# A change to a kernel

A Trainium2 kernel in Tile for eight cores. Each change is traced through the code before it is run; then its result is given, and at the end why.

## The inputs

From the reference program:

~~~python
kernel_name = 'mk_hybrid_d1_jaxref_r4_dce767'
_drawn_inputs = setup_float32
def setup_float32(seed: int=0):
    np.random.seed(seed)
    _w = jnp.asarray
    def _L0_attn_a_setup():
        import jax, jax.numpy as jnp
        import numpy as np
        B, L, D, H = (8, 1024, 256, 16)
        DK = D // H
        key = jax.random.key(0)
        x = jax.random.normal(key, (B, L, D), dtype=jnp.float32)
        return {'x': x}
    _L0_attn_a_in = _L0_attn_a_setup()
    def _L0_attn_b_setup():
        import jax, jax.numpy as jnp
        import numpy as np
        import math
        B, T, C = (4, 512, 256)
        H, DQK, DV = (16, 64, 64)
        key = jax.random.key(0)
        k1, k2, k3, k4, k5 = jax.random.split(key, 5)
        x_q = jax.random.normal(k1, (B, T, C), dtype=jnp.float32)
        w_q = jax.random.normal(k2, (H, DQK, C), dtype=jnp.float32) / math.sqrt(C)
        w_k = jax.random.normal(k3, (H, DQK, C), dtype=jnp.float32) / math.sqrt(C)
        w_v = jax.random.normal(k4, (H, DV, C), dtype=jnp.float32) / math.sqrt(C)
        w_o = jax.random.normal(k5, (DV * H, C), dtype=jnp.float32) / math.sqrt(C)
        return {'x_q': x_q, 'w_q': w_q, 'w_k': w_k, 'w_v': w_v, 'w_o': w_o}
    _L0_attn_b_in = _L0_attn_b_setup()
    def _L0_ffn_setup():
        import jax, jax.numpy as jnp
        import numpy as np
        NUM_EXPERTS = 8
        EXPERT_CAPACITY = 2.0
        DIM = 256
        HIDDEN_DIM = 1024
        key = jax.random.key(0)
        k_x, k_g, k_w1, k_w2 = jax.random.split(key, 4)
        n, t, d, f, e = (8, 256, DIM, HIDDEN_DIM, NUM_EXPERTS)
        x = jax.random.normal(k_x, (n, t, d), dtype=jnp.float32)
        gate_w = jax.random.normal(k_g, (e, d), dtype=jnp.float32) * 0.02
        w1 = jax.random.normal(k_w1, (e, d, f), dtype=jnp.float32) * 0.02
        w2 = jax.random.normal(k_w2, (e, f, d), dtype=jnp.float32) * 0.02
        return {'x': x, 'gate_w': gate_w, 'w1': w1, 'w2': w2}
    _L0_ffn_in = _L0_ffn_setup()
    _d = {'L0_attn_a_x': _L0_attn_a_in['x'], 'L0_attn_b_w_q': _L0_attn_b_in['w_q'], 'L0_attn_b_w_k': _L0_attn_b_in['w_k'], 'L0_attn_b_w_v': _L0_attn_b_in['w_v'], 'L0_attn_b_w_o': _L0_attn_b_in['w_o'], 'L0_ffn_gate_w': _L0_ffn_in['gate_w'], 'L0_ffn_w1': _L0_ffn_in['w1'], 'L0_ffn_w2': _L0_ffn_in['w2']}
    _x0 = _d['L0_attn_a_x']
    _d['L0_attn_a_x'] = jax.random.normal(jax.random.fold_in(jax.random.key(0), 1), (4, 1024, 256), dtype=_x0.dtype)
    del _x0
    return _d
def setup_float32(seed=0):
    import zlib
    import numpy as np
    out = dict(_drawn_inputs(seed))
    spreads = {}
    factors = {}
    for name, (base, spread) in spreads.items():
        noise = np.random.default_rng([zlib.crc32(name.encode()), seed]).standard_normal(out[name].shape)
        drawn = base * np.exp(spread * noise) if base else spread * noise
        out[name] = jnp.asarray(drawn.astype(out[name].dtype))
    for name, factor in factors.items():
        out[name] = (out[name] * factor).astype(out[name].dtype)
    return out
def setup_inputs():
    return {k: jnp.asarray(v).astype(jnp.bfloat16) for k, v in setup_float32(0).items()}
~~~

## The kernel

This version passes the check below.

~~~python
import numpy as np
from concourse import bass, mybir, masks
import concourse.tile as tile
from concourse.libnrt import (
    PhysicalAddress,
    get_dma_mask_from_physical,
    logical_to_physical_core_id,
)
F32 = mybir.dt.float32
BF16 = mybir.dt.bfloat16
I32 = mybir.dt.int32
ALU = mybir.AluOpType
ACTF = mybir.ActivationFunctionType
AX = mybir.AxisListType
POOL = mybir.EngineType.Pool
PI = float(np.pi)
GROUPS = [list(range(8))]
K = 256
NT = 8
NG = 16
ROUNDS = 5
def input_shard_spec():
    b = ("core_a", "core_b")
    return {
        "L0_attn_a_x": (b, None, None),
        "L0_attn_b_w_q": ("hbm", None, None),
        "L0_attn_b_w_k": ("hbm", None, None),
        "L0_attn_b_w_v": ("hbm", None, None),
        "L0_attn_b_w_o": ("hbm", None),
        "L0_ffn_w1": ("hbm", None, None),
        "L0_ffn_w2": ("hbm", None, None),
    }
def phys_of(logical, node_id_4):
    return logical_to_physical_core_id(logical, node_id_4 & 1, trn_type="TRN2")
class Kern:
    def __init__(self, tc, ins, outs):
        self.tc, self.nc, self.ins, self.out = tc, tc.nc, ins, outs[0]
    def send(self, transfers_of, dsts, srcs, count):
        tc = self.tc
        with tc.collective(replica_groups=GROUPS, shared_outs=dsts, sems=1, alternate_barrier_sems=True) as cc:
            for arm in tc.SwitchCoreId([POOL], n=256):
                lg = arm.logical
                rank, first = lg % 8, lg - lg % 8
                me = arm.pa.phys
                todo = transfers_of(rank)
                per = 16 // max(1, len(todo))
                taken, out = 0, []
                for to, dst, src in todo:
                    ph = phys_of(first + to, arm.node_id_4)
                    free = get_dma_mask_from_physical(me, ph) & ~taken
                    mine = [e for e in range(16) if free >> e & 1][:per]
                    m = sum(1 << e for e in mine)
                    taken |= m
                    pa = PhysicalAddress.from_phys(ph)
                    out.append(
                        bass.RemoteDMATransfer(
                            dma_engine_mask=m,
                            srcs=[src],
                            dsts=[bass.Dst(dst, rid=pa.rid, pnc=pa.pnc, write_sem=cc.sems[0].sem)],
                            alu_op=bass.HOSTGEN_ALU_COPY,
                        )
                    )
                if out:
                    cc.remote_dma_fused(out)
                n = count(rank) if callable(count) else 0
                if n:
                    cc.wait_inc(cc.sems[0], n, acquire=dsts)
            if not callable(count):
                cc.wait_inc(cc.sems[0], count, acquire=dsts)
    def rsqrt(self, out, var, n):
        nc = self.nc
        v = self.sm.tile([128, n], F32, name="rs_v")
        y = self.sm.tile([128, n], F32, name="rs_y")
        t = self.sm.tile([128, n], F32, name="rs_t")
        ib = self.sm.tile([128, n], I32, name="rs_i")
        nc.vector.tensor_scalar(out=v[:], in0=var, scalar1=1e-5, scalar2=None, op0=ALU.add)
        nc.vector.tensor_scalar(
            out=ib[:], in0=v[:].bitcast(I32), scalar1=-0.5, scalar2=float(0x5F3759DF),
            op0=ALU.mult, op1=ALU.add,
        )
        cur = ib[:].bitcast(F32)
        for it in range(3):
            nc.vector.tensor_tensor(out=t[:], in0=cur, in1=cur, op=ALU.mult)
            nc.vector.scalar_tensor_tensor(out=t[:], in0=t[:], scalar=-0.5, in1=v[:], op0=ALU.mult, op1=ALU.mult)
            dst = out if it == 2 else y[:]
            nc.vector.scalar_tensor_tensor(out=dst, in0=t[:], scalar=1.5, in1=cur, op0=ALU.add, op1=ALU.mult)
            cur = y[:]
    def layernorm(self, x, name):
        nc = self.nc
        st = self.sm.tile([128, NT, 6], F32, name="ln_st")
        mv = self.sm.tile([128, NT, 2], F32, name="ln_mv")
        rstd = self.sm.tile([128, NT], F32, name="ln_rstd")
        xn = self.act.tile([128, NT, 256], BF16, name=name, tag="xn")
        for b in range(NT):
            nc.vector.bn_stats(out=st[:, b, :], in_=x[:, b, :])
        for b in range(NT):
            nc.vector.bn_aggr(out=mv[:, b, :], in_=st[:, b, :])
        self.rsqrt(rstd[:], mv[:, :, 1], NT)
        for b in range(NT):
            nc.vector.tensor_scalar(
                out=xn[:, b, :], in0=x[:, b, :], scalar1=mv[:, b, 0:1], scalar2=rstd[:, b : b + 1],
                op0=ALU.subtract, op1=ALU.mult,
            )
        return xn
    def ps1(self, name, dtype=F32, shape=None):
        return self.psum.tile(shape or ([128, 512] if dtype == F32 else [128, 1024]), dtype, name=name, tag="one", bufs=4)
    def ps2(self, name, shape):
        return self.psum.tile(shape, F32, name=name, tag="two", bufs=2)
    def transposed(self, xn):
        nc = self.nc
        xt = self.act.tile([128, 2, 1024], BF16, name="xt", tag="xt")
        for c in range(2):
            ps = self.ps1("ps_xt", BF16)
            for b in range(NT):
                nc.tensor.transpose(ps[:, b * 128 : b * 128 + 128], xn[:, b, c * 128 : c * 128 + 128], self.ident[:])
            (nc.vector.tensor_copy if c == 0 else nc.scalar.copy)(xt[:, c, :], ps[:])
        return xt
    def setup(self):
        nc, ins = self.nc, self.ins
        cp = self.const
        self.x = cp.tile([128, NT, 256], BF16, name="x")
        xv = ins["L0_attn_a_x"][0, :, :].rearrange("(b p) d -> p b d", p=128)
        nc.sync.dma_start(out=self.x[:, 0:4, :], in_=xv[:, 0:4, :])
        nc.scalar.dma_start(out=self.x[:, 4:8, :], in_=xv[:, 4:8, :])
        self.pid_sp = nc.sync.partition_id()
        half_sp = nc.sync.snap(self.pid_sp % 2)
        self.half_dve = nc.vector.snap(nc.vector.partition_id() % 2)
        self.xo = cp.tile([128, 4, 256], BF16, name="xo")
        nc.sync.dma_start(out=self.xo[:], in_=xv[:, bass.ds(half_sp * 4, 4), :])
        gw = ins["L0_ffn_gate_w"]
        self.gw = cp.tile([8, 256], BF16, name="gw")
        nc.sync.dma_start(out=self.gw[0:4, :], in_=gw[bass.ds(half_sp * 4, 4), :])
        nc.sync.dma_start(out=self.gw[4:8, :], in_=gw[bass.ds(4 - half_sp * 4, 4), :])
        self.ident = cp.tile([128, 128], BF16, name="ident")
        masks.make_identity(nc, self.ident[:])
        self.ones = cp.tile([128, 128], BF16, name="ones")
        nc.vector.memset(self.ones[:], 1.0)
        self.upper = cp.tile([128, 128], BF16, name="upper")
        nc.gpsimd.affine_select(
            out=self.upper[:], in_=self.ones[:], compare_op=ALU.is_ge, fill=0.0, base=0,
            pattern=[[1, 128]], channel_multiplier=-1,
        )
        it = cp.tile([128, 256], I32, name="iota_i")
        nc.gpsimd.iota(it[:], pattern=[[1, 256]], base=0, channel_multiplier=0)
        self.iota = cp.tile([128, 256], BF16, name="iota")
        nc.vector.tensor_copy(self.iota[:], it[:])
        self.gfrac = cp.tile([128, ROUNDS, 4, NG], F32, name="gfrac")
        for r in range(ROUNDS):
            nc.vector.tensor_scalar(
                out=self.gfrac[:, r], in0=it[:, 0:NG].unsqueeze(1).to_broadcast([128, 4, NG]),
                scalar1=float(NG) ** -(r + 1), scalar2=None, op0=ALU.mult,
            )
        self.gT = cp.tile([128, 2, 8], BF16, name="gT")
        ps = self.ps1("ps_g", BF16)
        for c in range(2):
            nc.tensor.transpose(ps[:, c * 8 : c * 8 + 8], self.gw[:, c * 128 : c * 128 + 128], self.ident[0:8, 0:8])
        nc.vector.tensor_copy(self.gT[:], ps[:, 0:16].rearrange("p (c e) -> p c e", c=2))
    def load_weights(self, after):
        nc, ins, cp = self.nc, self.ins, self.const
        self.wraw = self.act.tile([128, 3, 4, 256], BF16, name="wraw", tag="P")
        self.wo = cp.tile([128, 4, 256], BF16, name="wo")
        self.w1 = cp.tile([128, 4, 2, 1024], BF16, name="w1")
        self.w2 = cp.tile([128, 4, 8, 256], BF16, name="w2")
        q = nc.sync
        def load(dst, first, src):
            nc.gpsimd.tensor_copy(first, after)
            q.dma_start(out=dst, in_=src)
        for i, n in enumerate(("q", "k", "v")):
            load(
                self.wraw[:, i], self.wraw[:, i, 0, 0:1],
                ins["L0_attn_b_w_" + n].rearrange("h d c -> (h d) c").rearrange("(a p) c -> p a c", p=128),
            )
        for e in range(4):
            load(self.w1[:, e], self.w1[:, e, 0, 0:1], ins["L0_ffn_w1"][e, :, :].rearrange("(k p) f -> p k f", p=128))
            load(self.w2[:, e], self.w2[:, e, 0, 0:1], ins["L0_ffn_w2"][e, :, :].rearrange("(k p) f -> p k f", p=128))
        load(self.wo[:], self.wo[:, 0, 0:1], ins["L0_attn_b_w_o"].rearrange("(a p) c -> p a c", p=128))
    def transpose_weights(self):
        nc, cp = self.nc, self.const
        self.wT = cp.tile([128, 3, 2, 512], BF16, name="wT")
        for i in range(3):
            ps = self.ps1("ps_w", BF16)
            for c in range(2):
                for a in range(4):
                    nc.tensor.transpose(
                        ps[:, c * 512 + a * 128 : c * 512 + a * 128 + 128],
                        self.wraw[:, i, a, c * 128 : c * 128 + 128], self.ident[:],
                    )
            nc.scalar.copy(self.wT[:, i].rearrange("p c f -> p (c f)"), ps[:])
    def stage_a(self):
        nc, tc = self.nc, self.tc
        xn = self.layernorm(self.x, "xn_a")
        mp = self.sm.tile([128, 4, 16], F32, name="mp")
        nc.vector.tensor_reduce(
            out=mp[:], in_=xn[:, bass.ds(self.half_dve * 4, 4), :].rearrange("p b (h k) -> p b k h", k=16),
            axis=AX.X, op=ALU.add,
        )
        mall = self.const.tile([128, 8, 64], F32, name="mall")
        with tc.collective(replica_groups=GROUPS, shared_outs=[mall[:]], sems=1) as cc:
            inc = cc.remote_dma_broadcast_einops(
                mall[:], mp[:].rearrange("p b k -> p (b k)"), remote_sem=cc.sems[0], repeat="R p f -> S p R f"
            )
            cc.wait_inc(cc.sems[0], inc, acquire=[mall[:]])
        self.load_weights(mall[:, 0, 0:1])
        mv = mall[:].rearrange("p (b h) f -> p b h f", b=4)
        m2 = self.sm.tile([128, 2, 2, 64], F32, name="m2")
        nc.vector.tensor_tensor(out=m2[:], in0=mv[:, 0:2], in1=mv[:, 2:4], op=ALU.add)
        m1 = self.sm.tile([128, 2, 64], F32, name="m1")
        nc.vector.tensor_tensor(out=m1[:], in0=m2[:, 0], in1=m2[:, 1], op=ALU.add)
        mb = self.sm.tile([128, 128], BF16, name="mb")
        nc.vector.tensor_scalar(out=mb[:], in0=m1[:].rearrange("p h f -> p (h f)"), scalar1=1.0 / 64, scalar2=None, op0=ALU.mult)
        mo = self.sm.tile([128, 64], BF16, name="mo")
        nc.vector.tensor_copy(mo[:], mb[:, bass.ds(self.half_dve * 64, 64)])
        mT = self.act.tile([16, 12, 128], BF16, name="mT")
        for q in range(2):
            n = 8 if q == 0 else 4
            src = mb if q == 0 else mo
            ps = self.ps1("ps_m", BF16)
            for b in range(n):
                nc.tensor.transpose(ps[0:16, b * 128 : b * 128 + 128], src[:, b * 16 : b * 16 + 16], self.ident[:])
            nc.vector.tensor_copy(
                mT[:, q * 8 : q * 8 + n, :].rearrange("k b t -> k (b t)"), ps[0:16, 0 : n * 128]
            )
        ab = self.act.tile([128, 4, 1024], BF16, name="ab", tag="b8a")
        s2 = self.act.tile([128, 4, 1024], BF16, name="s2", tag="b8b")
        nmx = self.sm.tile([128, 4], F32, name="nmx")
        for i in range(4):
            ps = self.ps2("ps_ang", [128, 1024])
            for h in range(2):
                nc.tensor.matmul(
                    ps[:, h * 512 : h * 512 + 512], lhsT=mT[:, 8 + i, :],
                    rhs=mT[:, h * 4 : h * 4 + 4, :].rearrange("k b t -> k (b t)"), start=True, stop=True,
                )
            nc.vector.tensor_scalar(out=ab[:, i, :], in0=ps[:], scalar1=PI, scalar2=-PI, op0=ALU.min, op1=ALU.max)
        for i in range(4):
            nc.scalar.activation(out=ab[:, i, :], in_=ab[:, i, :], func=ACTF.Sin, scale=0.5)
        for i in range(4):
            nc.vector.tensor_tensor(out=s2[:, i, :], in0=ab[:, i, :], in1=ab[:, i, :], op=ALU.mult)
            nc.vector.tensor_reduce(out=nmx[:, i : i + 1], in_=s2[:, i, :], axis=AX.X, op=ALU.max, negate=True)
        es = self.sm.tile([128, 4], F32, name="es")
        ri = self.sm.tile([128, 4], F32, name="ri")
        eT = self.act.tile([128, 8, 512], BF16, name="eT", tag="b8c")
        for i in range(4):
            nc.scalar.activation(
                out=ab[:, i, :], in_=s2[:, i, :], func=ACTF.Exp, bias=nmx[:, i : i + 1], accum_out=es[:, i : i + 1]
            )
        nc.vector.reciprocal(ri[:], es[:])
        x1o = self.act.tile([128, 4, 256], BF16, name="x1o")
        for i in range(4):
            ps = self.ps1("ps_eT", BF16)
            for j in range(NT):
                nc.tensor.transpose(ps[:, j * 128 : j * 128 + 128], ab[:, i, j * 128 : j * 128 + 128], self.ident[:])
            (nc.vector.tensor_copy if i % 2 else nc.scalar.copy)(
                eT[:, :, i * 128 : i * 128 + 128], ps[:].rearrange("p (j t) -> p j t", j=8)
            )
            po = self.ps1("ps_o")
            for j in range(NT):
                nc.tensor.matmul(
                    po[:, 0:256], lhsT=eT[:, j, i * 128 : i * 128 + 128], rhs=xn[:, j, :], start=j == 0, stop=j == NT - 1
                )
            nc.vector.scalar_tensor_tensor(
                out=x1o[:, i, :], in0=po[:, 0:256], scalar=ri[:, i : i + 1], in1=self.xo[:, i, :], op0=ALU.mult, op1=ALU.add
            )
        self.transpose_weights()
        x1 = self.act.tile([128, NT, 256], BF16, name="x1")
        def plan(rank):
            h = rank % 2
            dst = x1[:, h * 4 : h * 4 + 4, :]
            return [(rank, dst, x1o[:]), (rank ^ 1, dst, x1o[:])]
        self.send(plan, [x1[:]], [x1o[:]], 16)
        return x1
    def ffn(self, xr, lay, chunk_done=None):
        nc = self.nc
        xn = self.layernorm(xr, "xn_f%d" % lay)
        xt = self.transposed(xn)
        ps = self.ps1("ps_sc")
        for b in range(NT):
            for c in range(2):
                nc.tensor.matmul(
                    ps[:, b * 8 : b * 8 + 8], lhsT=xt[:, c, b * 128 : b * 128 + 128], rhs=self.gT[:, c, :],
                    start=c == 0, stop=c == 1,
                )
        sc = ps[:, 0:64].rearrange("p (b e) -> p b e", e=8)
        mx = self.sm.tile([128, NT], F32, name="g_mx")
        d = self.sm.tile([128, NT, 8], F32, name="g_d")
        sm = self.sm.tile([128, NT], F32, name="g_sm")
        p = self.sm.tile([128, NT, 4], F32, name="g_p")
        nc.vector.tensor_reduce(out=mx[:], in_=sc, axis=AX.X, op=ALU.max)
        nc.vector.tensor_tensor(out=d[:], in0=sc, in1=mx[:].unsqueeze(2).to_broadcast([128, NT, 8]), op=ALU.subtract)
        nc.scalar.activation(out=d[:], in_=d[:], func=ACTF.Exp)
        nc.vector.tensor_reduce(out=sm[:], in_=d[:], axis=AX.X, op=ALU.add)
        nc.vector.reciprocal(sm[:], sm[:])
        nc.vector.tensor_tensor(
            out=p[:], in0=d[:, :, 0:4], in1=sm[:].unsqueeze(2).to_broadcast([128, NT, 4]), op=ALU.mult
        )
        lo = self.sm.tile([128, 4], F32, name="s_lo")
        thr = self.sm.tile([128, 4, NG], F32, name="s_thr")
        tmp = self.sm.tile([128, 4, NG], F32, name="s_tmp")
        mk = self.sm.tile([128, NT, 4, NG], BF16, name="s_mk")
        pbc = p[:].unsqueeze(3).to_broadcast([128, NT, 4, NG])
        def count(thr_ap):
            for h in range(1):
                nc.vector.tensor_tensor(
                    out=mk[:].rearrange("p b e k -> p b (e k)").rearrange("p b (e k) -> p b e k", e=4),
                    in0=pbc, in1=thr_ap.unsqueeze(1).to_broadcast([128, NT, 4, NG]), op=ALU.is_ge,
                )
            pc = self.ps1("ps_cnt")
            for b in range(NT):
                nc.tensor.matmul(
                    pc[:, 0:64], lhsT=self.ones[:], rhs=mk[:, b].rearrange("p e k -> p (e k)"),
                    start=b == 0, stop=b == NT - 1,
                )
            return pc[:, 0:64].rearrange("p (e k) -> p e k", k=NG)
        for r in range(ROUNDS):
            if r:
                nc.vector.tensor_tensor(
                    out=thr[:], in0=self.gfrac[:, r], in1=lo[:].unsqueeze(2).to_broadcast([128, 4, NG]), op=ALU.add
                )
            th = thr[:] if r else self.gfrac[:, 0]
            cnt = count(th)
            nc.vector.scalar_tensor_tensor(out=tmp[:], in0=cnt, scalar=K - 0.5, in1=th, op0=ALU.is_ge, op1=ALU.mult)
            nc.vector.tensor_reduce(out=lo[:], in_=tmp[:], axis=AX.X, op=ALU.max)
        hi = self.sm.tile([128, 4], F32, name="s_hi")
        nc.vector.tensor_scalar(out=hi[:], in0=lo[:], scalar1=float(NG) ** -ROUNDS, scalar2=None, op0=ALU.add)
        m8 = self.sm.tile([128, NT, 8], BF16, name="s_m8")
        bc = lambda a: a.unsqueeze(1).to_broadcast([128, NT, 4])
        nc.vector.tensor_tensor(out=m8[:, :, 0:4], in0=p[:], in1=bc(hi[:]), op=ALU.is_ge)
        nc.vector.tensor_tensor(out=m8[:, :, 4:8], in0=p[:], in1=bc(lo[:]), op=ALU.is_ge)
        nc.vector.tensor_tensor(out=m8[:, :, 4:8], in0=m8[:, :, 4:8], in1=m8[:, :, 0:4], op=ALU.subtract)
        pcs = self.ps1("ps_cs")
        m8f = m8[:].rearrange("p b e -> p (b e)")
        nc.tensor.matmul(pcs[:, 0:64], lhsT=self.upper[:], rhs=m8f, start=True, stop=False, skip_group_check=True)
        for s in range(1, NT):
            nc.tensor.matmul(
                pcs[:, s * 8 : 64], lhsT=self.ones[:], rhs=m8f[:, 0 : 64 - s * 8], start=False, stop=s == NT - 1,
                skip_group_check=True,
            )
        png = self.ps1("ps_ng")
        for b in range(NT):
            nc.tensor.matmul(png[:, 0:4], lhsT=self.ones[:], rhs=m8[:, b, 0:4], start=b == 0, stop=b == NT - 1)
        R = self.sm.tile([128, 4], F32, name="s_R")
        nc.vector.tensor_scalar(out=R[:], in0=png[:, 0:4], scalar1=-1.0, scalar2=float(K), op0=ALU.mult, op1=ALU.add)
        cs = pcs[:, 0:64].rearrange("p (b e) -> p b e", e=8)
        sl = self.sm.tile([128, NT, 4], F32, name="s_sl")
        kp = self.sm.tile([128, NT, 4], F32, name="s_kp")
        nc.vector.tensor_tensor(out=sl[:], in0=cs[:, :, 4:8], in1=bc(R[:]), op=ALU.min)
        nc.vector.tensor_tensor(out=sl[:], in0=sl[:], in1=cs[:, :, 0:4], op=ALU.add)
        nc.vector.tensor_tensor(out=kp[:], in0=cs[:, :, 4:8], in1=bc(R[:]), op=ALU.is_le)
        nc.vector.tensor_tensor(out=kp[:], in0=kp[:], in1=m8[:, :, 4:8], op=ALU.mult)
        nc.vector.tensor_tensor(out=kp[:], in0=kp[:], in1=m8[:, :, 0:4], op=ALU.add)
        nc.vector.tensor_tensor(out=sl[:], in0=sl[:], in1=kp[:], op=ALU.mult)
        nc.vector.tensor_scalar(out=sl[:], in0=sl[:], scalar1=-1.0, scalar2=None, op0=ALU.add)
        P = self.act.tile([128, NT, 4, K], BF16, name="P", tag="P")
        for b in range(NT):
            for e in range(4):
                nc.vector.tensor_scalar(
                    out=P[:, b, e, :], in0=self.iota[:], scalar1=sl[:, b, e : e + 1], scalar2=None, op0=ALU.is_equal
                )
        xin = self.act.tile([128, 2, 4, K], BF16, name="xin", tag="xin")
        for ep in range(2):
            for c in range(2):
                ps = self.ps1("ps_gx")
                for b in range(NT):
                    nc.tensor.matmul(
                        ps[:], lhsT=xn[:, b, c * 128 : c * 128 + 128],
                        rhs=P[:, b, ep * 2 : ep * 2 + 2, :].rearrange("p e s -> p (e s)"), start=b == 0, stop=b == NT - 1,
                    )
                (nc.vector.tensor_copy if c else nc.scalar.copy)(
                    xin[:, c, ep * 2 : ep * 2 + 2, :].rearrange("p e s -> p (e s)"), ps[:]
                )
        G = self.act.tile([128, NT, 4, K], BF16, name="G", tag="G")
        for e in range(4):
            for b in range(NT):
                nc.vector.tensor_scalar(
                    out=G[:, b, e, :], in0=self.iota[:], scalar1=sl[:, b, e : e + 1], scalar2=p[:, b, e : e + 1],
                    op0=ALU.is_equal, op1=ALU.mult,
                )
        GT = self.act.tile([128, 4, 2, 1024], BF16, name="GT", tag="GT")
        h2 = self.act.tile([128, 4, 2, 256], BF16, name="h2", tag="h2")
        for e in range(4):
            hT = self.act.tile([128, 8, K], BF16, name="hT", tag="hT", bufs=2)
            for f2 in range(4):
                ps = self.ps1("ps_h")
                for f in (2 * f2, 2 * f2 + 1):
                    for c in range(2):
                        nc.tensor.matmul(
                            ps[:, (f % 2) * K : (f % 2) * K + K], lhsT=self.w1[:, e, c, f * 128 : f * 128 + 128],
                            rhs=xin[:, c, e, :], start=c == 0, stop=c == 1,
                        )
                nc.scalar.activation(
                    out=hT[:, 2 * f2 : 2 * f2 + 2, :].rearrange("p f s -> p (f s)"), in_=ps[:], func=ACTF.Gelu
                )
            ps = self.ps1("ps_h2")
            for s in range(2):
                for f in range(8):
                    nc.tensor.matmul(
                        ps[:, s * 256 : s * 256 + 256], lhsT=hT[:, f, s * 128 : s * 128 + 128], rhs=self.w2[:, e, f, :],
                        start=f == 0, stop=f == 7,
                    )
            nc.vector.tensor_copy(h2[:, e].rearrange("p s d -> p (s d)"), ps[:])
            for s in range(2):
                ps = self.ps1("ps_gt", BF16)
                for b in range(NT):
                    nc.tensor.transpose(
                        ps[:, b * 128 : b * 128 + 128], G[:, b, e, s * 128 : s * 128 + 128], self.ident[:]
                    )
                nc.vector.tensor_copy(GT[:, e, s, :], ps[:])
        yb = self.act.tile([128, NT, 256], BF16, name="yb", tag="yb")
        xy = self.act.tile([128, NT, 256], F32, name="xy", tag="xy")
        for b2 in range(4):
            ps = self.ps1("ps_y")
            for b in (2 * b2, 2 * b2 + 1):
                n = 0
                for e in range(4):
                    for s in range(2):
                        nc.tensor.matmul(
                            ps[:, (b % 2) * 256 : (b % 2) * 256 + 256], lhsT=GT[:, e, s, b * 128 : b * 128 + 128],
                            rhs=h2[:, e, s, :], start=n == 0, stop=n == 7,
                        )
                        n += 1
            psv = ps[:].rearrange("p (b d) -> p b d", b=2)
            nc.scalar.copy(yb[:, 2 * b2 : 2 * b2 + 2, :], psv)
            nc.vector.tensor_tensor(out=xy[:, 2 * b2 : 2 * b2 + 2, :], in0=psv, in1=xr[:, 2 * b2 : 2 * b2 + 2, :], op=ALU.add)
            if chunk_done and b2 % 2:
                chunk_done(b2 // 2, yb, xy)
        return yb, xy
    def pair_sum(self, yb, xy, name):
        nc = self.nc
        yp = self.act.tile([128, NT, 256], BF16, name=name + "_p", tag="yp")
        self.send(lambda r: [(r ^ 1, yp[:], yb[:])], [yp[:]], [yb[:]], 16)
        x = self.act.tile([128, NT, 256], F32, name=name, tag="xres")
        nc.vector.tensor_tensor(out=x[:], in0=xy[:], in1=yp[:], op=ALU.add)
        return x
    def attention(self, xr):
        nc = self.nc
        xn = self.layernorm(xr, "xn_b")
        xt = self.transposed(xn)
        qT = self.act.tile([128, 4, 1024], BF16, name="qT", tag="b8a")
        kT = self.act.tile([128, 4, 1024], BF16, name="kT", tag="b8b")
        v = self.act.tile([128, NT, 8, 65], BF16, name="v", tag="G")
        nc.gpsimd.memset(v[:, :, :, 64:65], 1.0)
        for i, t in ((0, qT), (1, kT)):
            for a in range(4):
                for h in range(2):
                    ps = self.ps1("ps_qk")
                    for c in range(2):
                        nc.tensor.matmul(
                            ps[:], lhsT=self.wT[:, i, c, a * 128 : a * 128 + 128], rhs=xt[:, c, h * 512 : h * 512 + 512],
                            start=c == 0, stop=c == 1,
                        )
                    (nc.vector.tensor_copy if i else nc.scalar.copy)(t[:, a, h * 512 : h * 512 + 512], ps[:])
        for b in range(NT):
            ps = self.ps1("ps_v")
            for c in range(2):
                nc.tensor.matmul(
                    ps[:], lhsT=xt[:, c, b * 128 : b * 128 + 128], rhs=self.wT[:, 2, c, :], start=c == 0, stop=c == 1
                )
            nc.vector.tensor_copy(v[:, b, :, 0:64], ps[:].rearrange("p (h d) -> p h d", h=8))
        y = self.act.tile([128, NT, 512], BF16, name="y_at", tag="b8c")
        yT = self.act.tile([128, 4, 1024], BF16, name="yT_at", tag="GT")
        ob = self.act.tile([128, NT, 256], BF16, name="ob", tag="yb")
        xy = self.act.tile([128, NT, 256], F32, name="xy_at", tag="xy")
        for th in range(2):
            for hp in range(4):
                py = [self.ps1("ps_ya"), self.ps1("ps_yb")]
                nsb = 4 * th + 4
                for sb in range(nsb):
                    t0 = max(sb * 128, th * 512)
                    w = th * 512 + 512 - t0
                    ps = self.ps2("ps_s", [128, 2, 512])
                    for u in range(2):
                        r = slice(u * 64, u * 64 + 64)
                        nc.tensor.matmul(
                            ps[:, u, 0:w], lhsT=kT[r, hp, sb * 128 : sb * 128 + 128], rhs=qT[r, hp, t0 : t0 + w],
                            start=True, stop=True,
                        )
                    E = self.act.tile([128, 2, 512], BF16, name="E", tag="E", bufs=4)
                    nc.scalar.activation(out=E[:, :, 0:w], in_=ps[:, :, 0:w], func=ACTF.Exp, scale=0.125)
                    if sb * 128 >= th * 512:
                        nc.vector.tensor_tensor(
                            out=E[:, :, 0:128], in0=E[:, :, 0:128],
                            in1=self.upper[:].unsqueeze(1).to_broadcast([128, 2, 128]), op=ALU.mult,
                        )
                    for u in range(2):
                        for tb in range(max(sb, 4 * th), 4 * th + 4):
                            o = (tb - 4 * th) * 65
                            nc.tensor.matmul(
                                py[u][:, o : o + 65], lhsT=E[:, u, tb * 128 - t0 : tb * 128 - t0 + 128],
                                rhs=v[:, sb, hp * 2 + u, :], start=sb == 0 and tb == 4 * th, stop=sb == nsb - 1,
                                skip_group_check=True,
                            )
                for u in range(2):
                    pv = py[u][:, 0:260].rearrange("p (b d) -> p b d", d=65)
                    rc = self.sm.tile([128, 4], F32, name="a_rc")
                    nc.vector.reciprocal(rc[:], pv[:, :, 64])
                    h = hp * 2 + u
                    nc.vector.tensor_tensor(
                        out=y[:, 4 * th : 4 * th + 4, h * 64 : h * 64 + 64], in0=pv[:, :, 0:64],
                        in1=rc[:].unsqueeze(2).to_broadcast([128, 4, 64]), op=ALU.mult,
                    )
            for a in range(4):
                ps = self.ps1("ps_yT", BF16)
                for b in range(4):
                    nc.tensor.transpose(
                        ps[:, b * 128 : b * 128 + 128], y[:, 4 * th + b, a * 128 : a * 128 + 128], self.ident[:]
                    )
                nc.vector.tensor_copy(yT[:, a, th * 512 : th * 512 + 512], ps[:, 0:512])
            for b2 in range(2 * th, 2 * th + 2):
                ps = self.ps1("ps_wo")
                for b in (2 * b2, 2 * b2 + 1):
                    for a in range(4):
                        nc.tensor.matmul(
                            ps[:, (b % 2) * 256 : (b % 2) * 256 + 256], lhsT=yT[:, a, b * 128 : b * 128 + 128],
                            rhs=self.wo[:, a, :], start=a == 0, stop=a == 3,
                        )
                psv = ps[:].rearrange("p (b d) -> p b d", b=2)
                nc.scalar.copy(ob[:, 2 * b2 : 2 * b2 + 2, :], psv)
                nc.vector.tensor_tensor(out=xy[:, 2 * b2 : 2 * b2 + 2, :], in0=psv, in1=xr[:, 2 * b2 : 2 * b2 + 2, :], op=ALU.add)
        return ob, xy
    def finish_chunk(self, c, yb, xy):
        nc = self.nc
        yp = self.act.tile([128, 2, 256], BF16, name="yp_f", tag="yp_f", bufs=2)
        fo = self.act.tile([128, 2, 256], BF16, name="fo", tag="fo", bufs=2)
        fin = self.act.tile([128, 8, 2, 256], BF16, name="fin", tag="G" if c else "P")
        b0 = 4 * c
        def plan(rank):
            h = (rank ^ 1) % 2
            return [(rank ^ 1, yp[:], yb[:, b0 + 2 * h : b0 + 2 * h + 2, :])]
        self.send(plan, [yp[:]], [yb[:, b0 : b0 + 4, :]], 16)
        nc.vector.tensor_tensor(
            out=fo[:], in0=xy[:, bass.ds(self.half_dve * 2 + b0, 2), :], in1=yp[:], op=ALU.add
        )
        self.send(
            lambda r: [(0, fin[:, r], fo[:])], [fin[:]], [fo[:]], lambda r: 96 if r == 0 else 0
        )
        ov = self.out.rearrange("n (c h b p) d -> p c n h b d", p=128, h=2, c=2)
        with self.tc.If(self.pid_sp == 0):
            for r in range(8):
                nc.sync.dma_start(out=ov[:, c, r // 2, r % 2], in_=fin[:, r])
    def run(self):
        tc, nc = self.tc, self.nc
        with (
            tc.sbuf_pool(name="const", bufs=1) as self.const,
            tc.sbuf_pool(name="act", bufs=1) as self.act,
            tc.sbuf_pool(name="sm", bufs=2) as self.sm,
            tc.psum_pool(name="psum", bufs=1) as self.psum,
        ):
            self.setup()
            x1 = self.stage_a()
            x2 = self.pair_sum(*self.ffn(x1, 0), "x2")
            x3 = self.pair_sum(*self.attention(x2), "x3")
            self.ffn(x3, 1, self.finish_chunk)
def kernel(tc, ins, outs):
    Kern(tc, ins, outs).run()
~~~

## The check

Each version is built for the chip and then run in the instruction-level simulator with its race detector on. The run must end, and the outputs must be finite and agree with the reference within bounds. A version can fail by a data race, a semaphore race, a deadlock, NaN or inf, wrong values, a read of memory that it has not written, or a refusal by the build. The simulator fills memory that was never written with NaN and refuses most reads of bytes that still belong to an earlier tile. Tile gives a tile its slot at its first write; tiles of one tag take their slots in the order in which the code first writes them, while other ready work may be reordered; a deadlock over slots is found when the kernel is built.

## Change 1, to the kernel above

~~~diff
--- before.py
+++ after.py
@@ -8,6 +8,8 @@
 )
 F32 = mybir.dt.float32
 BF16 = mybir.dt.bfloat16
+F16 = mybir.dt.float16
+U16 = mybir.dt.uint16
 I32 = mybir.dt.int32
 ALU = mybir.AluOpType
 ACTF = mybir.ActivationFunctionType
@@ -115,6 +117,21 @@
                 nc.tensor.transpose(ps[:, b * 128 : b * 128 + 128], xn[:, b, c * 128 : c * 128 + 128], self.ident[:])
             (nc.vector.tensor_copy if c == 0 else nc.scalar.copy)(xt[:, c, :], ps[:])
         return xt
+    def transposed2(self, xn):
+        nc = self.nc
+        xt = self.act.tile([128, 1024, 2], BF16, name="xt2", tag="xt")
+        for h in range(2):
+            ps = self.ps1("ps_xt", BF16)
+            psv = ps[:].rearrange("p (t c) -> p t c", c=2)
+            for b in range(4):
+                for c in range(2):
+                    nc.tensor.transpose(
+                        psv[:, b * 128 : b * 128 + 128, c], xn[:, 4 * h + b, c * 128 : c * 128 + 128], self.ident[:]
+                    )
+            (nc.vector.tensor_copy if h == 0 else nc.scalar.copy)(
+                xt[:, h * 512 : h * 512 + 512, :].rearrange("p t c -> p (t c)"), ps[:]
+            )
+        return xt
     def setup(self):
         nc, ins = self.nc, self.ins
         cp = self.const
@@ -140,10 +157,22 @@
             out=self.upper[:], in_=self.ones[:], compare_op=ALU.is_ge, fill=0.0, base=0,
             pattern=[[1, 128]], channel_multiplier=-1,
         )
-        it = cp.tile([128, 256], I32, name="iota_i")
-        nc.gpsimd.iota(it[:], pattern=[[1, 256]], base=0, channel_multiplier=0)
-        self.iota = cp.tile([128, 256], BF16, name="iota")
-        nc.vector.tensor_copy(self.iota[:], it[:])
+        it = cp.tile([128, 16], I32, name="iota_i")
+        nc.gpsimd.iota(it[:], pattern=[[1, 16]], base=0, channel_multiplier=0)
+        self.iota16 = cp.tile([128, 16], F16, name="iota16")
+        nc.vector.tensor_copy(self.iota16[:], it[:, 0:16])
+        ip = cp.tile([128, 12], I32, name="iota_p")
+        nc.gpsimd.iota(ip[:, 0:8], pattern=[[256, 8]], base=0, channel_multiplier=2)
+        nc.gpsimd.iota(ip[:, 8:10], pattern=[[128, 2]], base=1, channel_multiplier=1)
+        nc.gpsimd.iota(ip[:, 10:11], pattern=[[1, 1]], base=0, channel_multiplier=1)
+        self.tok2 = cp.tile([128, NT], F16, name="tok2")
+        nc.vector.tensor_copy(self.tok2[:], ip[:, 0:8])
+        self.pidx = cp.tile([128, 2], F32, name="pidx")
+        nc.vector.tensor_copy(self.pidx[:], ip[:, 8:10])
+        nc.vector.tensor_scalar(out=ip[:, 11:12], in0=ip[:, 10:11], scalar1=4, scalar2=None, op0=ALU.arith_shift_right)
+        self.sel8 = cp.tile([128, 8], F32, name="sel8")
+        nc.vector.tensor_tensor(out=self.sel8[:], in0=it[:, 0:8], in1=ip[:, 11:12].to_broadcast([128, 8]), op=ALU.is_equal)
+        nc.vector.tensor_scalar(out=self.sel8[:], in0=self.sel8[:], scalar1=1.0 / 1024, scalar2=None, op0=ALU.mult)
         self.gfrac = cp.tile([128, ROUNDS, 4, NG], F32, name="gfrac")
         for r in range(ROUNDS):
             nc.vector.tensor_scalar(
@@ -271,12 +300,12 @@
     def ffn(self, xr, lay, chunk_done=None):
         nc = self.nc
         xn = self.layernorm(xr, "xn_f%d" % lay)
-        xt = self.transposed(xn)
+        xt = self.transposed2(xn)
         ps = self.ps1("ps_sc")
         for b in range(NT):
             for c in range(2):
                 nc.tensor.matmul(
-                    ps[:, b * 8 : b * 8 + 8], lhsT=xt[:, c, b * 128 : b * 128 + 128], rhs=self.gT[:, c, :],
+                    ps[:, b * 8 : b * 8 + 8], lhsT=xt[:, b * 128 : b * 128 + 128, c], rhs=self.gT[:, c, :],
                     start=c == 0, stop=c == 1,
                 )
         sc = ps[:, 0:64].rearrange("p (b e) -> p b e", e=8)
@@ -292,6 +321,8 @@
         nc.vector.tensor_tensor(
             out=p[:], in0=d[:, :, 0:4], in1=sm[:].unsqueeze(2).to_broadcast([128, NT, 4]), op=ALU.mult
         )
+        pk = self.sm.tile([128, NT, 4], F32, name="g_pk")
+        nc.gpsimd.tensor_scalar(out=pk[:], in0=p[:], scalar1=1024.0, scalar2=None, op0=ALU.mult)
         lo = self.sm.tile([128, 4], F32, name="s_lo")
         thr = self.sm.tile([128, 4, NG], F32, name="s_thr")
         tmp = self.sm.tile([128, 4, NG], F32, name="s_tmp")
@@ -342,53 +373,88 @@
         cs = pcs[:, 0:64].rearrange("p (b e) -> p b e", e=8)
         sl = self.sm.tile([128, NT, 4], F32, name="s_sl")
         kp = self.sm.tile([128, NT, 4], F32, name="s_kp")
+        slb = self.sm.tile([128, NT, 4], BF16, name="s_slb")
+        si = self.sm.tile([128, 3, NT, 4], I32, name="s_si")
+        nc.vector.tensor_tensor(out=kp[:], in0=cs[:, :, 4:8], in1=bc(R[:]), op=ALU.is_le)
         nc.vector.tensor_tensor(out=sl[:], in0=cs[:, :, 4:8], in1=bc(R[:]), op=ALU.min)
+        nc.vector.tensor_tensor(out=kp[:], in0=kp[:], in1=m8[:, :, 4:8], op=ALU.mult)
         nc.vector.tensor_tensor(out=sl[:], in0=sl[:], in1=cs[:, :, 0:4], op=ALU.add)
-        nc.vector.tensor_tensor(out=kp[:], in0=cs[:, :, 4:8], in1=bc(R[:]), op=ALU.is_le)
-        nc.vector.tensor_tensor(out=kp[:], in0=kp[:], in1=m8[:, :, 4:8], op=ALU.mult)
         nc.vector.tensor_tensor(out=kp[:], in0=kp[:], in1=m8[:, :, 0:4], op=ALU.add)
-        nc.vector.tensor_tensor(out=sl[:], in0=sl[:], in1=kp[:], op=ALU.mult)
-        nc.vector.tensor_scalar(out=sl[:], in0=sl[:], scalar1=-1.0, scalar2=None, op0=ALU.add)
-        P = self.act.tile([128, NT, 4, K], BF16, name="P", tag="P")
-        for b in range(NT):
+        nc.vector.tensor_tensor(out=slb[:], in0=sl[:], in1=kp[:], op=ALU.mult)
+        nc.vector.tensor_scalar(out=si[:, 0], in0=slb[:], scalar1=-1.0, scalar2=None, op0=ALU.add)
+        nc.vector.tensor_scalar(out=si[:, 1], in0=si[:, 0], scalar1=4, scalar2=None, op0=ALU.arith_shift_right)
+        nc.vector.tensor_scalar(out=si[:, 2], in0=si[:, 0], scalar1=15, scalar2=None, op0=ALU.bitwise_and)
+        A = self.sm.tile([128, NT, 4, 16], F16, name="s_A", bufs=1)
+        B = self.sm.tile([128, NT, 4, 16], F16, name="s_B", bufs=1)
+        BV = self.sm.tile([128, 2, NT, 4, 16], F16, name="s_BV", bufs=1)
+        i16 = self.iota16[:].unsqueeze(1).to_broadcast([128, NT * 4, 16])
+        b16 = lambda k: si[:, k].rearrange("p b e -> p (b e)").unsqueeze(2).to_broadcast([128, NT * 4, 16])
+        fl = lambda t: t.rearrange("p b e k -> p (b e) k")
+        nc.vector.tensor_tensor(out=fl(B[:]), in0=b16(1), in1=i16, op=ALU.is_equal)
+        nc.vector.tensor_tensor(out=fl(A[:]), in0=b16(2), in1=i16, op=ALU.is_equal)
+        nc.vector.tensor_tensor(
+            out=BV[:, 0].rearrange("p b e k -> p b (e k)"), in0=B[:].rearrange("p b e k -> p b (e k)"),
+            in1=self.tok2[:].unsqueeze(2).to_broadcast([128, NT, 64]), op=ALU.mult,
+        )
+        nc.gpsimd.tensor_tensor(
+            out=fl(BV[:, 1]), in0=pk[:].rearrange("p b e -> p (b e)").unsqueeze(2).to_broadcast([128, NT * 4, 16]),
+            in1=fl(B[:]), op=ALU.mult,
+        )
+        idx = self.sm.tile([128, 5, 16], U16, name="s_idx", bufs=1)
+        pix = self.ps1("ps_ix")
+        pgs = self.ps1("ps_gs")
+        for k, po in ((0, pix), (1, pgs)):
             for e in range(4):
-                nc.vector.tensor_scalar(
-                    out=P[:, b, e, :], in0=self.iota[:], scalar1=sl[:, b, e : e + 1], scalar2=None, op0=ALU.is_equal
-                )
-        xin = self.act.tile([128, 2, 4, K], BF16, name="xin", tag="xin")
-        for ep in range(2):
-            for c in range(2):
-                ps = self.ps1("ps_gx")
                 for b in range(NT):
                     nc.tensor.matmul(
-                        ps[:], lhsT=xn[:, b, c * 128 : c * 128 + 128],
-                        rhs=P[:, b, ep * 2 : ep * 2 + 2, :].rearrange("p e s -> p (e s)"), start=b == 0, stop=b == NT - 1,
+                        po[:, e * 16 : e * 16 + 16], lhsT=A[:, b, e, :].unsqueeze(1).to_broadcast([128, 8, 16]),
+                        rhs=BV[:, k, b, e, :], start=b == 0, stop=b == NT - 1,
                     )
-                (nc.vector.tensor_copy if c else nc.scalar.copy)(
-                    xin[:, c, ep * 2 : ep * 2 + 2, :].rearrange("p e s -> p (e s)"), ps[:]
-                )
-        G = self.act.tile([128, NT, 4, K], BF16, name="G", tag="G")
+            if k == 0:
+                nc.vector.tensor_copy(idx[:, 0:4, :].rearrange("p e j -> p (e j)"), pix[:, 0:64])
+                nc.vector.memset(idx[:, 4, 0:1], 0)
+        xin = self.act.tile([128, 4 * K + 2, 2], BF16, name="xin", tag="xin")
+        ixf = idx[:].rearrange("p e j -> p (e j)")
         for e in range(4):
+            nc.gpsimd.indirect_copy(xin[:, e * K : e * K + K + 2, :], xt[:], ixf[:, e * 16 : e * 16 + 17], True)
+        gs = self.sm.tile([128, 4, 2], F32, name="s_gs")
+        gst = self.sm.tile([128, 8, 8], F32, name="s_gst")
+        nc.vector.tensor_tensor(
+            out=gst[:], in0=pgs[:, 0:64].rearrange("p (a j) -> p a j", j=8),
+            in1=self.sel8[:].unsqueeze(1).to_broadcast([128, 8, 8]), op=ALU.mult,
+        )
+        nc.vector.tensor_reduce(out=gs[:].rearrange("p e s -> p (e s)"), in_=gst[:], axis=AX.X, op=ALU.add)
+        GT = self.act.tile([128, 4, 2, 1024], BF16, name="GT", tag="GT")
+        for e in range(4):
+            pr = self.ps2("ps_row", [128, 1024])
             for b in range(NT):
+                nc.tensor.matmul(
+                    pr[:, b * 128 : b * 128 + 128], lhsT=slb[:, b, e : e + 1].to_broadcast([128, 128]),
+                    rhs=self.ident[:], start=True, stop=True,
+                )
+            row = self.act.tile([128, 1024], BF16, name="row", tag="row", bufs=2)
+            nc.scalar.copy(row[:], pr[:])
+            for h in range(2):
                 nc.vector.tensor_scalar(
-                    out=G[:, b, e, :], in0=self.iota[:], scalar1=sl[:, b, e : e + 1], scalar2=p[:, b, e : e + 1],
-                    op0=ALU.is_equal, op1=ALU.mult,
-                )
-        GT = self.act.tile([128, 4, 2, 1024], BF16, name="GT", tag="GT")
+                    out=GT[:, e, h, :], in0=row[:], scalar1=self.pidx[:, h : h + 1], scalar2=None, op0=ALU.is_equal
+                )
         h2 = self.act.tile([128, 4, 2, 256], BF16, name="h2", tag="h2")
-        for e in range(4):
-            hT = self.act.tile([128, 8, K], BF16, name="hT", tag="hT", bufs=2)
+        hTs = {}
+        def up(e):
+            hT = hTs[e] = self.act.tile([128, 8, K], BF16, name="hT", tag="hT", bufs=2)
             for f2 in range(4):
                 ps = self.ps1("ps_h")
                 for f in (2 * f2, 2 * f2 + 1):
                     for c in range(2):
                         nc.tensor.matmul(
                             ps[:, (f % 2) * K : (f % 2) * K + K], lhsT=self.w1[:, e, c, f * 128 : f * 128 + 128],
-                            rhs=xin[:, c, e, :], start=c == 0, stop=c == 1,
+                            rhs=xin[:, e * K : e * K + K, c], start=c == 0, stop=c == 1,
                         )
                 nc.scalar.activation(
                     out=hT[:, 2 * f2 : 2 * f2 + 2, :].rearrange("p f s -> p (f s)"), in_=ps[:], func=ACTF.Gelu
                 )
+        def down(e):
+            hT = hTs[e]
             ps = self.ps1("ps_h2")
             for s in range(2):
                 for f in range(8):
@@ -396,14 +462,15 @@
                         ps[:, s * 256 : s * 256 + 256], lhsT=hT[:, f, s * 128 : s * 128 + 128], rhs=self.w2[:, e, f, :],
                         start=f == 0, stop=f == 7,
                     )
-            nc.vector.tensor_copy(h2[:, e].rearrange("p s d -> p (s d)"), ps[:])
-            for s in range(2):
-                ps = self.ps1("ps_gt", BF16)
-                for b in range(NT):
-                    nc.tensor.transpose(
-                        ps[:, b * 128 : b * 128 + 128], G[:, b, e, s * 128 : s * 128 + 128], self.ident[:]
-                    )
-                nc.vector.tensor_copy(GT[:, e, s, :], ps[:])
+                nc.vector.tensor_scalar(
+                    out=h2[:, e, s, :], in0=ps[:, s * 256 : s * 256 + 256], scalar1=gs[:, e, s : s + 1], scalar2=None,
+                    op0=ALU.mult,
+                )
+        for e in range(5):
+            if e < 4:
+                up(e)
+            if e:
+                down(e - 1)
         yb = self.act.tile([128, NT, 256], BF16, name="yb", tag="yb")
         xy = self.act.tile([128, NT, 256], F32, name="xy", tag="xy")
         for b2 in range(4):
~~~

### Trace

1. Hunks in order.
 - New dtype names `F16` and `U16`.
 - `transposed2`: tile `xt2` [128,1024,2] in tag "xt", two PSUM tiles in tag "one", transposes into stepped columns.
 - `setup`: `it` shrinks to 16 columns. `iota16`, `ip`, `tok2`, `pidx` and `sel8` are new; `self.iota` goes.
 - `ffn` scores read `xt[:, tokens, c]`.
 - `pk` is new on GpSimd.
 - The slot arithmetic is reordered; `slb` and `si` are new.
 - `P`, `G` and the gather matmuls are replaced by `A`, `B`, `BV`, `idx`, `pix`, `pgs` and `indirect_copy` into `xin` [128,1026,2].
 - `gs` is new; GT is built from `row` and `pidx`.
 - The expert loop is split into `up` and `down`, and the gate moves to the h2 copy.

2. Names. `self.iota` was read only by the removed P and G loops. `gfrac` reads `it[:, 0:NG]` with NG=16, which is the whole new width. `transposed` stays for `attention`. Every column of `ip` used has a writer: 0:8, 8:10 and 10:11 by iota, then 11:12 by the shift.

3. Constants. `tok2[p,b]` = 256b+2p = 2·token, at most 2046, an integer that F16 holds exactly. `pidx[p,h]` = 1+p+128h. `ip[:,11]` = p>>4, so `sel8[p,j]` is 1/1024 where j = p//16 and 0 elsewhere. The shift goes int32 to int32. In `sel8`'s compare both inputs start at partition 0, so the Vector two-quadrant hazard does not arise.

4. `transposed2` placement. For h=0, b=0, c=0 the output is `psv[:, 0:128, 0]`, slots 0,2,...,254. For c=1 it is slots 1,3,...,255. At b=3, c=1 the last slot is 1023, and h=1 repeats this on a second tile. By access pattern, all 1024 slots of each tile are written before `xt[:, h*512 : h*512 + 512, :]` is copied. The tile is 2 KiB, one bank, and PE writes are in program order.

5. Is a stepped 2-byte transpose output sound? The Trainium skill's PSUM page says that on silicon such a transpose fills a 4-byte word with two slots, and that a stepped output lands at other addresses than its pattern gives. Under that rule, element 1 of c=0 would fall in word 0 beside element 0, and odd words would be missed. That is a fault on the chip. The check runs in the simulator, though, and the printed material names NaN fill, tile ownership and a read of memory not written as its memory rules. Whether it pairs slots or the builder refuses the step is not printed. This remains open and is the largest risk.

6. Scores. `lhsT=xt[:, b*128 : b*128+128, c]` is [128,128] with a 2-element step in SBUF, channel half c, matching `gT[:, c]`. A later dimension stepping within one partition is legal.

7. Slots. `sl` = min(eq count, R) + gt count, at most 256; `kp` is 0 or 1. `slb` is the product, integers 0..256, exact in BF16. `si[:,0]` = slot or -1. For -1 the shift gives -1 and the and gives 15. B compares -1 with 0..15 and is all zero, so dropped tokens add nothing. Slot 255 gives high 15, low 15. Moving the `kp` compare before the min changes no value, since neither overwrites the other's input.

8. `BV`. `BV[:,0]` is B times 2·token, exact. `BV[:,1]` is 1024·p times B in F16, from `pk`; the scale is undone by `sel8`. GpSimd reads only SBUF for `pk`, `B` and `BV`. Rounding is about 2^-11 relative, finer than the old BF16 `G`.

9. Index matmul. `lhsT` repeats A's 16 columns eight times, giving 128 output partitions, so partition q holds low = q%16. For e=0, b=0 starts and b=7 stops on columns 0:16; e=3 uses 48:64. Groups in the bank are consecutive, so a later start clears no unfinished sum. `pix[q, e*16+j]` = 2·token for slot 16j+q%16. Exactly 256 slots per expert are filled, because R tops the count up to K. Each product has a single nonzero term, so the result is exact.

10. `idx` before its reads. Columns 0..63 come from `pix`, column 64 from the memset. For e=0 the read is columns 0:17, where column 16 is expert 1's first; for e=3 it is 48:65. All 17 are written. The 258 output rows need indices 0..257, and 17×16=272 are offered. For e=3 the output ends at row 768+258=1026, the tile's extent. The two extra rows of e=0 land at 256 and 257 and are overwritten by e=1.

11. Index units. `xt` has two elements per token and indices are 2·token, so an element-unit index reaches 2046 and its pair 2047 of 2048. The Trainium skill does not give the operand rules of this gather. The even index agrees with a flat-element reading; a row reading would go out of range. The factor two fits the former only.

12. Gates. `pgs[p, e*16+j]` reshaped to a=2e+s, j in 0..7 denotes slot 128s+16j+p%16. `sel8` picks j=p//16, so `gs[p,e,s]` is the gate of slot 128s+p. `down` scales h2 row s·128+p by it, which matches.

13. GT. For each b, the broadcast `slb` column times the identity gives `pr[m, b*128+n]` = slb of token n. Each 128-column write stays in one of the two banks. `row` is exact in BF16. `GT[p,e,h,t]` = 1 where slot+1 = 1+p+128h. Dropped tokens hold 0, and `pidx` starts at 1, so none match.

14. Rotation. "one" has four slots: `pcs`, `png`, `pix` and `pgs` can coexist. `ps_h` then reuses slots whose readers precede it: `pcs` before `slb`, `pgs` before `gst`. "two" is used by `ps_row`, two slots, with the `row` copy releasing each. `hT` with two slots: up0, up1, down0, up2, down1; up2 needs down0, which precedes it. No cycle appears.

15. Space. P and G tags drop from 16 KiB to at most about 8.3 KiB each, covering `row` (8 KiB for two slots) and the small tiles. `xin` grows by 8 bytes.

16. Weighing. Gather, gates and scatter hold together in arithmetic, initialisation and ordering. The riskiest access is the stepped transpose of step 5, followed by the gather's index units. With the access pattern honoured, the copy `xt[:, h * 512 : h * 512 + 512, :]` reads only written slots. If the simulator models word pairs, an unwritten-word read would come first. The forecast leans to passing the simulator check, with that reservation.

Verdict before the run: it passes the check (chance of passing: 60 in 100).

### Result

The version was refused by the build.

~~~text
AssertionError: matmul: the stationary operand (lhsT) lowers to [[512, 128], [0, 8], [1, 16]], which must be a [K, M] pattern with exactly one free dimension (got 3 dims including the partition dim); slice or rearrange lhsT so its free dims merge (the compiler back end: "RHS AP can only have one free dimension")
~~~

## Trying a fix

The builder refuses a stationary operand with two free dimensions. Its pattern [[512, 128], [0, 8], [1, 16]] is `A[:, b, e, :].unsqueeze(1).to_broadcast([128, 8, 16])`: the row of `A` is 8·4·16 = 512 elements, and the eight repeats have step 0 beside 16 columns of step 1. A step of 0 over 8 cannot merge with that run. Step 9 took this view as usable. The change's index matmul set it off. A repair can supply the same 128 columns as one run, so `pix` and `pgs` still reach all 128 partitions. Copying `A` eightfold into a [128, NT, 4, 128] tile does so and leaves the values alone. Tag "P" has room, since its former large tile is gone. The other broadcast stationary operand, `slb[:, b, e : e + 1].to_broadcast([128, 128])`, has one free dimension, as does the stepped `xt` slice.

~~~diff
--- before.py
+++ after.py
@@ -393,4 +393,9 @@
         nc.vector.tensor_tensor(out=fl(B[:]), in0=b16(1), in1=i16, op=ALU.is_equal)
         nc.vector.tensor_tensor(out=fl(A[:]), in0=b16(2), in1=i16, op=ALU.is_equal)
+        AR = self.act.tile([128, NT, 4, 128], F16, name="AR", tag="P")
+        nc.vector.tensor_copy(
+            AR[:].rearrange("p b e (r k) -> p (b e) r k", k=16),
+            fl(A[:]).unsqueeze(2).to_broadcast([128, NT * 4, 8, 16]),
+        )
         nc.vector.tensor_tensor(
             out=BV[:, 0].rearrange("p b e k -> p b (e k)"), in0=B[:].rearrange("p b e k -> p b (e k)"),
@@ -408,5 +413,5 @@
                 for b in range(NT):
                     nc.tensor.matmul(
-                        po[:, e * 16 : e * 16 + 16], lhsT=A[:, b, e, :].unsqueeze(1).to_broadcast([128, 8, 16]),
+                        po[:, e * 16 : e * 16 + 16], lhsT=AR[:, b, e, :],
                         rhs=BV[:, k, b, e, :], start=b == 0, stop=b == NT - 1,
                     )
~~~

`AR[:, b, e, :]` is 128 adjacent elements, one free dimension, and column 16r + k holds `A`'s column k. The tile takes 8 KiB, the size `fin` already gives tag "P", so the total does not grow. Its slot follows `wraw` and precedes `fin`, the order the old P tile had. The risks are faults the refusal hid: the operand rules of `indirect_copy`, and the 2-byte stepped transposes if word pairs are modelled. They weigh more than the patch itself. Chance of passing: 62 in 100.

The patched version stopped with an error in the simulator.

~~~text
concourse.bass_interp.WorkerFailure: Worker process crashed during simulation: 2 (exit code 1), 5 (exit code 1)
Worker 2 raised ValueError: I-717: a transpose of bfloat16 elements into ps_xt_716 with access pattern [[1024, 128], [2, 128]] ([step in elements, count], the partitions first). The tensor engine writes 2-byte slots (a 1-byte element takes a whole slot) two at a time, as one aligned 4-byte word, so some of these elements would land at other addresses than the pattern gives. Use one run of adjacent slots, or runs of an even number of adjacent slots that each start on a 4-byte boundary.
(The other workers' errors are in this exception's `raised`, and on stderr.)
~~~

### A second try, on top of the first

The first fault is gone: the build accepted `AR`, and a fault it hid now shows. Step 5 left this one open. The message's pattern [[1024, 128], [2, 128]] on `ps_xt` is `psv[:, b * 128 : b * 128 + 128, c]` in `transposed2`: 128 slots of 2 bytes, stepped by 2, because `psv` puts channel half `c` innermost. TensorE writes such slots two at a time as one aligned word, so neighbours in the pattern would not land two slots apart. A repair can give each transpose 128 adjacent slots from an even start, and still leave `xt` as [token, c] for the scores and `indirect_copy`. Holding `c` outermost in PSUM does the first; the copy to SBUF, where the pair rule does not apply, can interleave. The other printed transposes already write adjacent, even runs.

~~~diff
--- before.py
+++ after.py
@@ -123,12 +123,12 @@
         for h in range(2):
             ps = self.ps1("ps_xt", BF16)
-            psv = ps[:].rearrange("p (t c) -> p t c", c=2)
+            psv = ps[:].rearrange("p (c t) -> p c t", c=2)
             for b in range(4):
                 for c in range(2):
                     nc.tensor.transpose(
-                        psv[:, b * 128 : b * 128 + 128, c], xn[:, 4 * h + b, c * 128 : c * 128 + 128], self.ident[:]
+                        psv[:, c, b * 128 : b * 128 + 128], xn[:, 4 * h + b, c * 128 : c * 128 + 128], self.ident[:]
                     )
             (nc.vector.tensor_copy if h == 0 else nc.scalar.copy)(
-                xt[:, h * 512 : h * 512 + 512, :].rearrange("p t c -> p (t c)"), ps[:]
+                xt[:, h * 512 : h * 512 + 512, :].rearrange("p t c -> p c t"), psv
             )
         return xt
~~~

Each transpose now fills slots c·512 + b·128 onward, 128 in a row from an even start, and the eight of one `h` cover all 1024. The copy puts PSUM slot c·512 + t at token h·512 + t, half c, so later readers see the layout they expect. No tile changes size. What remains is the index unit and 17-column tail of `indirect_copy`, and the gate and scatter arithmetic. The trace found the arithmetic sound. Chance of passing: 74 in 100.

The patched version passed the check.

The passing run shows that the builder accepts `AR` and the simulator accepts the adjacent transpose runs; it was not made on a chip. The patch cures both faults and keeps the gather. It gives up reading `A` in place, at the price of a Vector copy and of a place in tag "P", and the flat copy in `transposed2`, which now interleaves. The two patches passed together; the second was never run without the first.

## Why change 1 failed

The deciding rule is the builder's: a matmul's stationary operand has exactly one free dimension beside the partitions. Two free dimensions merge only where the outer step equals the inner step times the inner count, here 1·16 = 16, and the broadcast's outer step is 0. The single column of `slb` repeated 128 times needs one dimension, and it stands in the passing version.

The second fault, which the refusal hid, has its rule in the Trainium skill's PSUM page and in the simulator's message: a 2-byte transpose writes two slots at a time as one aligned 4-byte word. Its output must be one adjacent run or even runs that start on 4-byte boundaries.

Before the change, the large gather matmuls took a plain 128-column slice of `xn` as `lhsT`, and `transposed` wrote each block to 128 adjacent slots.

On a chip. The build refuses this version, so no program exists and nothing reaches a chip.

The trace in hindsight. Step 9 went wrong. It checked the values, start flags and columns of the index matmuls, but took the operand itself as legal. Writing out its step and count pairs would have shown two free dimensions; the same exercise clears step 13's broadcast.

Step 5 found the second fault and left open whether the check models it. The first patched version answered that: the build took the stepped output, and the simulator stopped on it. With a fault already established for the chip, step 16's lean towards passing gave it too little weight. Step 16 also named the wrong symptom: the simulator, which does model the pairs, refused the transpose itself and not a later read of an unwritten word.

Steps 11 and 14 are borne out for the patched version: the gather by even indices agrees with the reference, and the slots of tags "one" and "two" raise no deadlock. Step 15 has a wrong number: `row` is [128, 1024] in BF16, 2 KiB per partition, so its two slots take 4 KiB and not 8 KiB; this has no bearing on either fault.

To carry over. When a broadcast or rearranged view becomes a matmul's stationary operand, write its step and count pairs: beside the partition dimension they must merge into one, and a step of 0 over a run of several columns does not. For a transpose of 1- or 2-byte elements, write out the output's pairs too: by the simulator's message they must be one run of adjacent slots, or runs of an even number of adjacent slots that each start on a 4-byte boundary.
